# A change to a kernel

A Trainium2 kernel in raw Bass. Each change is traced through the code before it is run; then its result is given, and at the end why.

## The reference

~~~python
import numpy as np
import jax
import jax.numpy as jnp
def _softmax(x, axis=-1):
    return jax.nn.softmax(x, axis=axis)
def _gelu(x):
    return jax.nn.gelu(x, approximate=True)
def _silu(x):
    return jax.nn.silu(x)
def _sigmoid(x):
    return jax.nn.sigmoid(x)
def _layernorm(x, axis=-1, eps=1e-05):
    m = jnp.mean(x, axis=axis, keepdims=True)
    v = jnp.var(x, axis=axis, keepdims=True)
    return (x - m) / jnp.sqrt(v + eps)
def _scatter_add(tgt, idx, src, axis=0):
    return tgt.at[idx].add(src)
def _segment_sum(src, seg, n):
    return jax.ops.segment_sum(src, seg, n)
kernel_name = 'mk_adj_resnorm_d1_adj_r2_32e0d1'
def setup_inputs(seed: int=0):
    np.random.seed(seed)
    _w = jnp.asarray
    def _rec_inputs():
        import jax
        import jax.numpy as jnp
        _gk = jax.random.key(seed)
        x = -8.776e-05 + 1 * jax.random.normal(jax.random.fold_in(_gk, 1), (8192, 128), jnp.float32)
        _a = jax.random.bernoulli(jax.random.fold_in(_gk, 2), 0.000244141, (8192, 8192))
        _a = jnp.logical_or(_a, jnp.eye(8192, dtype=bool))
        _af = _a.astype(jnp.float32)
        _af = _af * jax.random.uniform(jax.random.fold_in(_gk, 3), (8192, 8192), jnp.float32, 0.05, 1)
        adj = _af
        return (x, adj)
    x, adj = _rec_inputs()
    def _L0_gnn_setup():
        import jax, jax.numpy as jnp
        import numpy as np
        N = 10000
        D = 128
        F = 128
        K = F // 8
        key = jax.random.key(seed)
        k1, k2, k3, k4, k5 = jax.random.split(key, 5)
        h = jax.random.normal(k1, (N, D), dtype=jnp.float32)
        adj = jax.random.uniform(k2, (N, N), dtype=jnp.float32)
        W1 = jax.random.normal(k3, (D, K), dtype=jnp.float32) * 0.05
        W2 = jax.random.normal(k4, (K, D, F), dtype=jnp.float32) * 0.05
        b = jax.random.normal(k5, (K, F), dtype=jnp.float32) * 0.05
        return {'h': h, 'adj': adj, 'W1': W1, 'W2': W2, 'b': b}
    _L0_gnn_all = _L0_gnn_setup()
    _L0_gnn_in = {k: v for k, v in _L0_gnn_all.items() if k in ('W1', 'W2', 'b')}
    del _L0_gnn_all
    return {'x': x, 'adj': adj, 'L0_gnn_W1': _L0_gnn_in['W1'], 'L0_gnn_W2': _L0_gnn_in['W2'], 'L0_gnn_b': _L0_gnn_in['b']}
def reference(x, adj, L0_gnn_W1, L0_gnn_W2, L0_gnn_b):
    import jax
    import jax.numpy as jnp
    def _L0_gnn_ref(h, adj, W1, W2, b):
        import jax, jax.numpy as jnp
        import numpy as np
        N = 10000
        D = 128
        F = 128
        K = F // 8
        node = h @ W1
        hw = jnp.einsum('nc,kcf->nkf', h, W2)
        x = jnp.einsum('nk,nkf->nf', node, hw)
        x = adj @ x
        x = x + node @ b
        return jax.nn.relu(x)
    x = _layernorm(x + _L0_gnn_ref(x, adj, L0_gnn_W1, L0_gnn_W2, L0_gnn_b), axis=-1)
    return x
_drawn_inputs = setup_inputs
def setup_inputs(seed=0):
    import zlib
    import numpy as np
    out = dict(_drawn_inputs(seed))
    spreads = {}
    factors = {}
    for name, (base, spread) in spreads.items():
        noise = np.random.default_rng([zlib.crc32(name.encode()), seed]).standard_normal(out[name].shape)
        drawn = base * np.exp(spread * noise) if base else spread * noise
        out[name] = jnp.asarray(drawn.astype(out[name].dtype))
    for name, factor in factors.items():
        out[name] = (out[name] * factor).astype(out[name].dtype)
    return out
~~~

## The kernel

This version passes the check below.

~~~python
from contextlib import ExitStack
import concourse.bass as bass
from concourse import mybir
F32 = mybir.dt.float32
F32R = mybir.dt.float32r
ALU = mybir.AluOpType
ACT = mybir.ActivationFunctionType
P = 128
SQ = 32
NG = P // SQ
ROWS = 512
RG = ROWS // SQ
QT = ROWS // P
COLS = 1024
GC = COLS // NG
TC = COLS // P
HT = TC // 2
SPLIT = 5
LOP = 4
NATIVE = TC - SPLIT
ARING = 4
TRING = 2
SRING = 8
EPS = 1e-05
def graph_norm_kernel(nc, x, adj, W1, W2, b, out):
    N, D = x.shape
    K, _, F = W2.shape
    CH = N // COLS
    NB = N // ROWS
    KB = 512 // F
    KG = K // KB
    ORDER = (0, 2, 1, 3)
    KA = K // 2
    KV = K - KA
    SUMS = 2
    FOLDS = 2
    assert D == P and F == P and N % COLS == 0 and NB % 2 == 0
    assert KG == len(ORDER) and KA == 8 and LOP == SPLIT - 1
    assert (SPLIT * CH) % SRING == 0 and CH % ARING == 0 and CH % TRING == 0
    adj_v = adj.rearrange("(n r i) (c g j) -> n c g i r j", r=RG, i=SQ, c=CH, g=NG)
    x_cols = x.rearrange("(c g t i) d -> c g i t d", g=NG, t=TC, i=SQ)
    x_rows = x.rearrange("(n q p) d -> n p q d", q=QT, p=P)
    out_rows = out.rearrange("(n q p) d -> n p q d", q=QT, p=P)
    node_dram = nc.dram_tensor("node_transposed", [K, N], F32).ap()
    node_store_v = node_dram.rearrange("k (c g h i) -> c h k g i", g=NG, h=2, i=HT * SQ)
    node_load_v = node_dram.rearrange("k (n i) -> n k i", i=ROWS)
    with ExitStack() as ctx:
        def sem(name):
            return ctx.enter_context(nc.semaphore(name))
        def sb(name, shape, dtype=F32, scope=ctx):
            return scope.enter_context(nc.sbuf_tensor(name, shape, dtype))
        a_ring = sb("a_ring", [P, ARING, RG, GC])
        mix_hi = sb("mix_hi", [P, CH, SPLIT, F], F32R)
        mix_lo = sb("mix_lo", [P, CH, SPLIT, F], F32R)
        mix_f32 = sb("mix_f32", [P, CH, NATIVE, F])
        b_sb = sb("b_sb", [K, F])
        ones = sb("ones", [P, P])
        ident = sb("ident", [P, P])
        eps_sb = sb("eps_sb", [P, 1])
        nodeT = sb("nodeT", [K, 2, NG, HT * SQ])
        node_blk = sb("node_blk", [K, 2, ROWS])
        x_blk = sb("x_blk", [P, 2, QT, D])
        relu_sb = sb("relu_sb", [P, ROWS])
        y_sb = sb("y_sb", [P, QT, F])
        o_sb = sb("o_sb", [P, QT, F])
        stats = sb("stats", [P, QT, 6])
        mv = sb("mv", [P, QT, 2])
        std = sb("std", [P, QT])
        rstd = sb("rstd", [P, QT])
        with ExitStack() as early:
            w2_hi = sb("w2_hi", [P, K, F], F32R, early)
            w2_lo = sb("w2_lo", [P, K, F], F32R, early)
            w1_sb = sb("w1_sb", [P, K], scope=early)
            xc = sb("xc", [P, 2, HT, D], scope=early)
            xT = sb("xT", [P, 2, HT, P], scope=early)
            xT_hi = sb("xT_hi", [P, 2, HT, P], F32R, early)
            xT_lo = sb("xT_lo", [P, 2, HT, P], F32R, early)
            node = sb("node", [P, 2, HT, K], scope=early)
            scaled = sb("scaled", [P, 2, KA, F], scope=early)
            w2_sb = scaled[:].rearrange("p s k f -> p (s k) f")
            folded_sum = sb("folded_sum", [P, 2, 2, F], scope=early)
            part = sb("part", [P, 2, 2, F], scope=early)
            mix_raw = sb("mix_raw", [P, SPLIT, F], scope=early)
        hi_ring = sb("hi_ring", [P, SRING, ROWS], F32R)
        lo_ring = sb("lo_ring", [P, SRING, ROWS], F32R)
        t_ring = [sb(f"t_ring{s}", [P, TC, ROWS]) for s in reversed(range(TRING))][::-1]
        bank = [ctx.enter_context(nc.psum_tensor(f"bank{i}", [P, 512], F32)) for i in range(7)]
        acc = bank[0:2]
        prod = bank[0:4]
        turned_x = bank[4]
        node_ps = bank[5]
        nodeT_ps = bank[6]
        turned_o = bank[6]
        w1_in = sem("w1_in")
        w2_in = sem("w2_in")
        ones_set = sem("ones_set")
        ident_set = sem("ident_set")
        w2_hi_done = sem("w2_hi_done")
        w2_lo_done = sem("w2_lo_done")
        x_in = [sem(f"x_in{h}") for h in range(2)]
        x_turned = sem("x_turned")
        xT_copied = sem("xT_copied")
        xT_hi_done = sem("xT_hi_done")
        xT_lo_done = sem("xT_lo_done")
        node_done = sem("node_done")
        nodeT_copied = sem("nodeT_copied")
        node_copied = sem("node_copied")
        node_stored = [sem(f"node_stored{h}") for h in range(2)]
        prod_done = sem("prod_done")
        scaled_done = sem("scaled_done")
        folded = sem("folded")
        added = sem("added")
        summed = sem("summed")
        mix_lo_done = sem("mix_lo_done")
        mix_hi_done = sem("mix_hi_done")
        a_in = [sem(f"a_in{s}") for s in range(ARING)]
        transposed = sem("transposed")
        hi_done = sem("hi_done")
        lo_pool = sem("lo_pool")
        lo_dve = sem("lo_dve")
        native_used = sem("native_used")
        split_used = sem("split_used")
        node_in = [sem(f"node_in{s}") for s in range(2)]
        xb_in = [sem(f"xb_in{s}") for s in range(2)]
        acc_done = sem("acc_done")
        relu_done = sem("relu_done")
        o_turned = sem("o_turned")
        y_done = sem("y_done")
        stats_done = sem("stats_done")
        mv_done = sem("mv_done")
        std_done = sem("std_done")
        rstd_done = sem("rstd_done")
        normed = sem("normed")
        out_stored = sem("out_stored")
        UPC = 2
        def load_adj(eng, blk, c, groups):
            s = c % ARING
            for g in groups:
                eng.dma_start(a_ring[SQ * g:SQ * (g + 1), s], adj_v[blk, c, g]).then_inc(a_in[s], 16)
        def load_x_chunk(eng, c):
            for h in range(2):
                for g in range(NG):
                    eng.dma_start(xc[SQ * g:SQ * (g + 1), h],
                                  x_cols[c, g, :, HT * h:HT * (h + 1), :]).then_inc(x_in[h], 16)
        def next_chunk(blk, c):
            return (blk, c + ARING) if c + ARING < CH else (blk + 1, c + ARING - CH)
        TILES = TC * CH
        block = ctx.enter_context(nc.Block())
        @block.sync
        def _(sp):
            load_x_chunk(sp, 0)
            sp.dma_start(w1_sb[:], W1).then_inc(w1_in, 16)
            sp.dma_start(w2_sb, W2.rearrange("k c f -> c k f")).then_inc(w2_in, 16)
            sp.dma_start(b_sb[:], b).then_inc(w2_in, 16)
            def store_node(c, h):
                sp.wait_ge(nodeT_copied, 2 * c + h + 1)
                sp.dma_start(node_store_v[c, h], nodeT[:, h]).then_inc(node_stored[h], 16)
            def turn_over(c):
                sp.wait_ge(x_turned, 2 * c)
                load_x_chunk(sp, c)
                for h in range(2):
                    store_node(c - 1, h)
            turn_over(1)
            for c in range(ARING):
                load_adj(sp, 0, c, (0, 1))
            with sp.Fori(2, CH) as c:
                turn_over(c)
            for h in range(2):
                store_node(CH - 1, h)
            for h in range(2):
                sp.wait_ge(node_stored[h], 16 * CH)
            def store_out(blk):
                sp.wait_ge(normed, blk + 1)
                sp.dma_start(out_rows[blk], o_sb[:]).then_inc(out_stored, 16)
            def step(blk, par, first, last):
                for c in range(CH):
                    if not (last and c + ARING >= CH):
                        sp.wait_ge(transposed, UPC * (CH * blk + c + 1))
                        load_adj(sp, *next_chunk(blk, c), (0, 1))
                    if c == 0:
                        if not first:
                            sp.wait_ge(acc_done, blk - 1)
                        sp.dma_start(node_blk[:, par], node_load_v[blk]).then_inc(node_in[par], 16)
                    if c == 3:
                        if not first:
                            sp.wait_ge(y_done, blk - 1)
                        sp.dma_start(x_blk[:, par], x_rows[blk]).then_inc(xb_in[par], 16)
                    if c == CH - 1 and not (first and par == 0):
                        store_out(blk - 1)
            for par in range(2):
                step(par, par, True, False)
            with sp.Fori(1, NB // 2 - 1) as pair:
                for par in range(2):
                    step(2 * pair + par, par, False, False)
            for par in range(2):
                step(NB - 2 + par, par, False, par == 1)
            store_out(NB - 1)
            sp.wait_ge(out_stored, 16 * NB)
        @block.gpsimd
        def _(pool):
            nc.gpsimd.memset(eps_sb[:], EPS)
            nc.gpsimd.memset(ones[:], 1.0).then_inc(ones_set, 1)
            pool.wait_ge(ones_set, 1)
            nc.gpsimd.affine_select(out=ident[:], in_=ones[:], compare_op=ALU.is_equal, fill=0.0, base=0,
                                    pattern=[[-1, P]], channel_multiplier=1).then_inc(ident_set, 1)
            def lo_of_x(c, h, first):
                u = 2 * c + h
                pool.wait_ge(xT_hi_done, u + 1)
                if not first:
                    pool.wait_ge(prod_done, KG * HT * (u - 1))
                nc.gpsimd.tensor_tensor(xT_lo[:, h], xT[:, h], xT_hi[:, h], ALU.subtract).then_inc(xT_lo_done, 1)
            def fold(c, t, first):
                tile = TC * c + t
                par = t % 2
                sc = scaled[:, par]
                pool.wait_ge(scaled_done, KA * (tile + 1))
                nc.gpsimd.tensor_tensor(sc[:, 0:4], sc[:, 0:4], sc[:, 4:8], ALU.add).then_inc(folded, 1)
                pool.wait_ge(folded, FOLDS * tile + 1)
                if not (first and t < 2):
                    pool.wait_ge(summed, SUMS * (tile - 1))
                nc.gpsimd.tensor_tensor(folded_sum[:, par], sc[:, 0:2], sc[:, 2:4], ALU.add).then_inc(folded, 1)
            def lo_of_mix(c, t0, t1):
                pool.wait_ge(mix_hi_done, c + 1)
                nc.gpsimd.tensor_tensor(mix_lo[:, c, t0:t1], mix_raw[:, t0:t1], mix_hi[:, c, t0:t1],
                                        ALU.subtract).then_inc(mix_lo_done, 1)
            def fold_chunk(c, first, last):
                for t in range(TC):
                    if t % HT == 1 and not (last and t > HT):
                        h = 1 - t // HT
                        lo_of_x(c + t // HT, h, first and h == 1)
                    fold(c, t, first)
                    if t == TC - 2:
                        lo_of_mix(c, 0, 2)
                lo_of_mix(c, 2, SPLIT)
            lo_of_x(0, 0, True)
            fold_chunk(0, True, False)
            with pool.Fori(1, CH - 1) as c:
                fold_chunk(c, False, False)
            fold_chunk(CH - 1, False, True)
            pool.wait_ge(summed, SUMS * TILES)
            pool.wait_ge(mix_lo_done, 2 * CH)
            def step(blk):
                for c in range(CH):
                    for t in range(LOP):
                        u = CH * blk + c
                        i = SPLIT * u + t
                        s = (SPLIT * c + t) % SRING
                        pool.wait_ge(hi_done, i + 1)
                        if not (isinstance(i, int) and i < SRING):
                            pool.wait_ge(split_used, i - SRING + 1)
                        nc.gpsimd.tensor_tensor(lo_ring[:, s], t_ring[c % TRING][:, t], hi_ring[:, s],
                                                ALU.subtract).then_inc(lo_pool, 1)
            step(0)
            with pool.Fori(1, NB) as blk:
                step(blk)
        @block.scalar
        def _(act):
            def copy_x(c, h, first):
                u = 2 * c + h
                act.wait_ge(x_turned, u + 1)
                if not first:
                    act.wait_ge(prod_done, KG * HT * (u - 1))
                    act.wait_ge(xT_lo_done, u - 1)
                nc.scalar.copy(xT[:, h].rearrange("p t n -> p (t n)"), turned_x[:]).then_inc(xT_copied, 1)
            def hi_of_x(c, h):
                act.wait_ge(xT_copied, 2 * c + h + 1)
                nc.scalar.copy(xT_hi[:, h], xT[:, h]).then_inc(xT_hi_done, 1)
            def copy_node(c, h, first):
                u = 2 * c + h
                act.wait_ge(node_done, u + 1)
                if not first:
                    act.wait_ge(scaled_done, KA * HT * (u - 1))
                    act.wait_ge(added, KV * HT * (u - 1))
                nc.scalar.copy(node[:, h].rearrange("p t k -> p (t k)"),
                               node_ps[:, 0:HT * K]).then_inc(node_copied, 1)
            def copy_nodeT(c, h, first):
                act.wait_ge(node_done, 2 * c + h + 1)
                if not first:
                    act.wait_ge(node_stored[h], 16 * c)
                nc.scalar.copy(nodeT[:, h].rearrange("k g (t i) -> k t g i", t=HT),
                               nodeT_ps[0:K, :].rearrange("k (t g i) -> k t g i", t=HT, g=NG)
                               ).then_inc(nodeT_copied, 1)
            def hi_of_mix(c):
                act.wait_ge(summed, SUMS * (TC * c + SPLIT))
                nc.scalar.copy(mix_hi[:, c], mix_raw[:]).then_inc(mix_hi_done, 1)
            def scale_bank(c, t, q, first):
                tile = TC * c + t
                h, par = t // HT, t % 2
                if t % HT == 0:
                    act.wait_ge(node_copied, 2 * c + h + 1)
                if first and t == 0:
                    act.wait_ge(w2_lo_done, KG)
                if not (first and t < 2):
                    act.wait_ge(folded, FOLDS * (tile - 1))
                act.wait_ge(prod_done, KG * tile + ORDER.index(q) + 1)
                for k in range(KB * q, KB * (q + 1)):
                    nc.scalar.activation(scaled[:, par, k], prod[q][:, F * (k % KB):F * (k % KB + 1)],
                                         ACT.Copy, scale=node[:, h, t % HT, k:k + 1]).then_inc(scaled_done, 1)
            def scale_chunk(c, first, last):
                for t in range(TC):
                    scale_bank(c, t, 0, first)
                    h = 1 - t // HT
                    nxt = (c + t // HT, h)
                    more = not (last and h == 0)
                    other = first and h == 1
                    if more and t % HT == 1:
                        hi_of_x(*nxt)
                    if more and t % HT == 2:
                        copy_node(*nxt, other)
                    if more and t % HT == 3:
                        copy_nodeT(*nxt, other)
                    scale_bank(c, t, 1, first)
                    if more and t % HT == 0:
                        copy_x(*nxt, other)
                    if t == SPLIT + 1:
                        hi_of_mix(c)
            copy_x(0, 0, True)
            hi_of_x(0, 0)
            act.wait_ge(w2_in, 32)
            for q in ORDER:
                nc.scalar.copy(w2_hi[:, KB * q:KB * (q + 1)], w2_sb[:, KB * q:KB * (q + 1)]).then_inc(w2_hi_done, 1)
            copy_node(0, 0, True)
            copy_nodeT(0, 0, True)
            scale_chunk(0, True, False)
            for c in range(ARING):
                load_adj(act, 0, c, (2, 3))
            with act.Fori(1, CH - 1) as c:
                scale_chunk(c, False, False)
            scale_chunk(CH - 1, False, True)
            act.wait_ge(summed, SUMS * TILES)
            act.wait_ge(mix_lo_done, 2 * CH)
            def relu(blk, par):
                act.wait_ge(acc_done, blk + 1)
                act.wait_ge(o_turned, blk)
                nc.scalar.activation(relu_sb[:], acc[par][:], ACT.Relu).then_inc(relu_done, 1)
            def deviation(blk):
                act.wait_ge(mv_done, QT * (blk + 1))
                act.wait_ge(rstd_done, blk)
                nc.scalar.activation(std[:], mv[:, :, 1], ACT.Sqrt, bias=eps_sb[:]).then_inc(std_done, 1)
            def step(blk, par, first, last):
                for c in range(CH):
                    u = CH * blk + c
                    act.wait_ge(transposed, UPC * (u + 1))
                    if not (last and c + ARING >= CH):
                        load_adj(act, *next_chunk(blk, c), (2, 3))
                    for t in range(SPLIT):
                        i = SPLIT * u + t
                        s = (SPLIT * c + t) % SRING
                        if not (isinstance(i, int) and i < SRING):
                            act.wait_ge(split_used, i - SRING + 1)
                        nc.scalar.copy(hi_ring[:, s], t_ring[c % TRING][:, t]).then_inc(hi_done, 1)
                    if c == 1 and not (first and par == 0):
                        relu(blk - 1, 1 - par)
                    if c == 4 and not (first and par == 0):
                        deviation(blk - 1)
            for par in range(2):
                step(par, par, True, False)
            with act.Fori(1, NB // 2 - 1) as pair:
                for par in range(2):
                    step(2 * pair + par, par, False, False)
            for par in range(2):
                step(NB - 2 + par, par, False, par == 1)
            relu(NB - 1, 1)
            deviation(NB - 1)
        @block.vector
        def _(dve):
            def transpose(u, c, h):
                if not (isinstance(u, int) and u < TRING):
                    if h == 1:
                        dve.wait_ge(hi_done, SPLIT * (u - TRING + 1))
                        dve.wait_ge(lo_pool, LOP * (u - TRING + 1))
                        dve.wait_ge(lo_dve, u - TRING + 1)
                    else:
                        dve.wait_ge(native_used, u - TRING + 1)
                tiles = slice(SPLIT, TC) if h == 0 else slice(0, SPLIT)
                src = a_ring[:, c % ARING].rearrange("p r (t i) -> p t r i", i=SQ)[:, tiles]
                nc.vector.transpose(t_ring[c % TRING][:, tiles].rearrange("p t (r i) -> p t r i", i=SQ), src
                                    ).then_inc(transposed, 1)
            def combine(c, t, first):
                tile = TC * c + t
                h, par = t // HT, t % 2
                if not (first and t < 2):
                    dve.wait_ge(summed, SUMS * (tile - 1))
                for n in range(KV):
                    k = KA + n
                    if k % KB == 0:
                        dve.wait_ge(prod_done, KG * tile + ORDER.index(k // KB) + 1)
                    if not (first and t == 0 and n < 2):
                        dve.wait_ge(added, KV * tile + n - 1)
                    src = prod[k // KB][:, F * (k % KB):F * (k % KB + 1)]
                    factor = node[:, h, t % HT, k:k + 1]
                    dst = part[:, par, n % 2]
                    if n < 2:
                        ins = nc.vector.tensor_scalar(dst, src, factor, None, ALU.mult)
                    else:
                        ins = nc.vector.scalar_tensor_tensor(out=dst, in0=src, scalar=factor, in1=dst,
                                                             op0=ALU.mult, op1=ALU.add)
                    ins.then_inc(added, 1)
                    if not (first and t == 0):
                        last_c, last_t = (c, t - 1) if t else (c - 1, TC - 1)
                        if n == KB - 1:
                            join(last_c, last_t)
                        if n == KB + 1:
                            complete(last_c, last_t)
            def join(c, t):
                tile = TC * c + t
                dve.wait_ge(added, KV * (tile + 1))
                dve.wait_ge(folded, FOLDS * (tile + 1))
                nc.vector.tensor_tensor(part[:, t % 2], part[:, t % 2], folded_sum[:, t % 2],
                                        ALU.add).then_inc(summed, 1)
            def complete(c, t):
                dve.wait_ge(summed, SUMS * (TC * c + t) + 1)
                dst = mix_raw[:, t] if t < SPLIT else mix_f32[:, c, t - SPLIT]
                nc.vector.tensor_tensor(dst, part[:, t % 2, 0], part[:, t % 2, 1], ALU.add).then_inc(summed, 1)
            def combine_chunk(c, first, last):
                for t in range(TC):
                    if t % HT == 0:
                        dve.wait_ge(node_copied, 2 * c + t // HT + 1)
                    if t == 1 and not first:
                        dve.wait_ge(mix_lo_done, 2 * c)
                    combine(c, t, first)
                    if last and t in (2, 5):
                        if t == 2:
                            dve.wait_ge(a_in[0], 16 * NG)
                        transpose(0, 0, t // 3)
            for n, q in enumerate(ORDER):
                dve.wait_ge(w2_hi_done, n + 1)
                w = slice(KB * q, KB * (q + 1))
                nc.vector.tensor_tensor(w2_lo[:, w], w2_sb[:, w], w2_hi[:, w], ALU.subtract).then_inc(w2_lo_done, 1)
            combine_chunk(0, True, False)
            with dve.Fori(1, CH - 1) as c:
                combine_chunk(c, False, False)
            combine_chunk(CH - 1, False, True)
            join(CH - 1, TC - 1)
            complete(CH - 1, TC - 1)
            dve.wait_ge(summed, SUMS * TILES)
            dve.wait_ge(mix_lo_done, 2 * CH)
            def lo_part(u, c):
                i = SPLIT * u + LOP
                s = (SPLIT * c + LOP) % SRING
                dve.wait_ge(hi_done, i + 1)
                if not (isinstance(i, int) and i < SRING):
                    dve.wait_ge(split_used, i - SRING + 1)
                nc.vector.tensor_tensor(lo_ring[:, s], t_ring[c % TRING][:, LOP], hi_ring[:, s],
                                        ALU.subtract).then_inc(lo_dve, 1)
            def finish(pair, par, stage):
                blk = 2 * pair + par
                if stage == 0:
                    dve.wait_ge(o_turned, blk + 1)
                    dve.wait_ge(xb_in[par], 16 * (pair + 1))
                    nc.vector.tensor_tensor(y_sb[:].rearrange("p q f -> p (q f)"), turned_o[:],
                                            x_blk[:, par].rearrange("p q f -> p (q f)"), ALU.add
                                            ).then_inc(y_done, 1)
                if stage == 1:
                    dve.wait_ge(y_done, blk + 1)
                    for q in range(QT):
                        nc.vector.bn_stats(stats[:, q], y_sb[:, q]).then_inc(stats_done, 1)
                if stage == 2:
                    for q in range(QT):
                        nc.vector.bn_aggr(mv[:, q], stats[:, q]).then_inc(mv_done, 1)
                if stage == 3:
                    dve.wait_ge(std_done, blk + 1)
                    nc.vector.reciprocal(rstd[:], std[:]).then_inc(rstd_done, 1)
                if stage == 4:
                    dve.wait_ge(rstd_done, blk + 1)
                    dve.wait_ge(out_stored, 16 * blk)
                    for q in range(QT):
                        ins = nc.vector.tensor_scalar(o_sb[:, q], y_sb[:, q], mv[:, q, 0:1],
                                                      rstd[:, q:q + 1], ALU.subtract, ALU.mult)
                    ins.then_inc(normed, 1)
            def before_variances(blk):
                dve.wait_ge(stats_done, QT * (blk + 1))
                dve.wait_ge(std_done, blk)
            STAGE_AT = {8: 0, 9: 1, 10: 2, 12: 3, 14: 4}
            def step(pair, par, first):
                blk = 2 * pair + par
                for c in range(CH):
                    u = CH * blk + c
                    early = first and c == 0
                    dve.wait_ge(a_in[c % ARING], 16 * NG * (CH // ARING * blk + c // ARING + 1))
                    for h in range(2):
                        stage = STAGE_AT.get(UPC * c + h)
                        if stage == 2 and not first:
                            before_variances(blk - 1)
                        if not early:
                            transpose(u, c, h)
                        if stage is not None and not first:
                            finish(pair - 1 + par, 1 - par, stage)
                    if not (first and c == 0):
                        lo_part(u - 1, (c - 1) % CH)
            for par in range(2):
                step(0, par, par == 0)
            with dve.Fori(1, NB // 2) as pair:
                for par in range(2):
                    step(pair, par, False)
            lo_part(NB * CH - 1, CH - 1)
            for stage in range(5):
                if stage == 2:
                    before_variances(NB - 1)
                finish(NB // 2 - 1, 1, stage)
        @block.tensor
        def _(pe):
            def turn_x(c, h):
                u = 2 * c + h
                pe.wait_ge(x_in[h], 16 * NG * (c + 1))
                pe.wait_ge(xT_copied, u)
                for t in range(HT):
                    ins = nc.tensor.transpose(turned_x[:, P * t:P * (t + 1)], xc[:, h, t], ident[:])
                ins.then_inc(x_turned, 1)
            def make_node(c, h):
                u = 2 * c + h
                pe.wait_ge(xT_copied, u + 1)
                pe.wait_ge(node_copied, u)
                pe.wait_ge(nodeT_copied, u)
                nc.tensor.matmul(nodeT_ps[0:K, :], w1_sb[:], xT[:, h].rearrange("p t n -> p (t n)"),
                                 start=True, stop=True)
                for t in range(HT):
                    ins = nc.tensor.matmul(node_ps[:, K * t:K * (t + 1)], xT[:, h, t], w1_sb[:],
                                           start=True, stop=True)
                ins.then_inc(node_done, 1)
            def products(c, t, first):
                h = t // HT
                if t % HT == 0:
                    pe.wait_ge(xT_hi_done, 2 * c + h + 1)
                    pe.wait_ge(xT_lo_done, 2 * c + h + 1)
                hi, lo = xT_hi[:, h, t % HT], xT_lo[:, h, t % HT]
                for n, q in enumerate(ORDER):
                    if first and t == 0:
                        pe.wait_ge(w2_lo_done, n + 1)
                    elif q < KG // 2:
                        pe.wait_ge(scaled_done, KA * (TC * c + t - 1) + KB * (q + 1))
                    else:
                        pe.wait_ge(added, KV * (TC * c + t - 1) + KB * (q - KG // 2 + 1))
                    w = slice(KB * q, KB * (q + 1))
                    w_hi = w2_hi[:, w].rearrange("p k f -> p (k f)")
                    w_lo = w2_lo[:, w].rearrange("p k f -> p (k f)")
                    nc.tensor.matmul(prod[q][:], lo, w_hi, start=True, stop=False)
                    nc.tensor.matmul(prod[q][:], hi, w_lo, start=False, stop=False)
                    nc.tensor.matmul(prod[q][:], hi, w_hi, start=False, stop=True).then_inc(prod_done, 1)
            def mix_chunk(c, first, last):
                for t in range(TC):
                    products(c, t, first)
                    h = 1 - t // HT
                    if not (last and h == 0):
                        if t % HT == 0:
                            turn_x(c + t // HT, h)
                        if t % HT == 1:
                            make_node(c + t // HT, h)
            pe.wait_ge(ident_set, 1)
            turn_x(0, 0)
            pe.wait_ge(w1_in, 16)
            make_node(0, 0)
            mix_chunk(0, True, False)
            with pe.Fori(1, CH - 1) as c:
                mix_chunk(c, False, False)
            mix_chunk(CH - 1, False, True)
            pe.wait_ge(summed, SUMS * TILES)
            pe.wait_ge(mix_lo_done, 2 * CH)
            def turn_result(blk):
                pe.wait_ge(relu_done, blk + 1)
                pe.wait_ge(y_done, blk)
                for q in range(QT):
                    ins = nc.tensor.transpose(turned_o[:, P * q:P * (q + 1)], relu_sb[:, P * q:P * (q + 1)],
                                              ident[:])
                ins.then_inc(o_turned, 1)
            def step(pair, par, first):
                blk = 2 * pair + par
                if not first:
                    pe.wait_ge(relu_done, blk - 1)
                sums = acc[par][:]
                for c in range(CH):
                    u = CH * blk + c
                    pe.wait_ge(transposed, UPC * u + 1)
                    for t in range(SPLIT, TC):
                        ins = nc.tensor.matmul(sums, mix_f32[:, c, t - SPLIT], t_ring[c % TRING][:, t],
                                               start=(c == 0 and t == SPLIT), stop=False)
                    ins.then_inc(native_used, 1)
                    for t in range(SPLIT):
                        s = (SPLIT * c + t) % SRING
                        pe.wait_ge(hi_done, SPLIT * u + t + 1)
                        if t < LOP:
                            pe.wait_ge(lo_pool, LOP * u + t + 1)
                        else:
                            pe.wait_ge(lo_dve, u + 1)
                        nc.tensor.matmul(sums, mix_lo[:, c, t], hi_ring[:, s], start=False, stop=False)
                        nc.tensor.matmul(sums, mix_hi[:, c, t], lo_ring[:, s], start=False, stop=False)
                        nc.tensor.matmul(sums, mix_hi[:, c, t], hi_ring[:, s], start=False, stop=False
                                         ).then_inc(split_used, 1)
                    if c == 1 and not (first and par == 0):
                        turn_result(blk - 1)
                pe.wait_ge(node_in[par], 16 * (pair + 1))
                nc.tensor.matmul(sums, b_sb[:], node_blk[:, par], start=False, stop=True
                                 ).then_inc(acc_done, 1)
            for par in range(2):
                step(0, par, True)
            with pe.Fori(1, NB // 2) as pair:
                for par in range(2):
                    step(pair, par, False)
            turn_result(NB - 1)
def kernel(x, adj, L0_gnn_W1, L0_gnn_W2, L0_gnn_b):
    import numpy as np
    import concourse.bacc as bacc
    from concourse.bass_utils import run_bass_kernel_spmd
    nc = bacc.Bacc("TRN2", target_bir_lowering=False, num_devices=1)
    arrays = {"x": x, "adj": adj, "W1": L0_gnn_W1, "W2": L0_gnn_W2, "b": L0_gnn_b}
    arrays = {name: np.ascontiguousarray(a) for name, a in arrays.items()}
    ins = [nc.dram_tensor(name, a.shape, mybir.dt.from_np(a.dtype), kind="ExternalInput").ap()
           for name, a in arrays.items()]
    out = nc.dram_tensor("out", x.shape, F32, kind="ExternalOutput").ap()
    graph_norm_kernel(nc, *ins, out)
    return run_bass_kernel_spmd(nc, [arrays], core_ids=[0]).results[0]["out"]
~~~

## The check

Each version is built for the chip and then run in the instruction-level simulator with its race detector on. The run must end, and the outputs must be finite and agree with the reference within bounds. A version can fail by a data race, a semaphore race, a deadlock, NaN or inf, wrong values, a read of memory that it has not written, or a refusal by the build. The simulator fills memory that was never written with NaN and refuses most reads of bytes that still belong to an earlier tile.

## Change 1, to the kernel above

~~~diff
--- before.py
+++ after.py
@@ -35,6 +35,8 @@
     SUMS = 2
     FOLDS = 2
     assert D == P and F == P and N % COLS == 0 and NB % 2 == 0
+    TERMS = 3
+    assert TERMS * K <= P and 2 * K == SQ and TC * K == P
     assert KG == len(ORDER) and KA == 8 and LOP == SPLIT - 1
     assert (SPLIT * CH) % SRING == 0 and CH % ARING == 0 and CH % TRING == 0
     adj_v = adj.rearrange("(n r i) (c g j) -> n c g i r j", r=RG, i=SQ, c=CH, g=NG)
@@ -42,7 +44,7 @@
     x_rows = x.rearrange("(n q p) d -> n p q d", q=QT, p=P)
     out_rows = out.rearrange("(n q p) d -> n p q d", q=QT, p=P)
     node_dram = nc.dram_tensor("node_transposed", [K, N], F32).ap()
-    node_store_v = node_dram.rearrange("k (c g h i) -> c h k g i", g=NG, h=2, i=HT * SQ)
+    node_store_v = node_dram.rearrange("k (c g t i) -> c t k g i", g=NG, t=TC, i=SQ)
     node_load_v = node_dram.rearrange("k (n i) -> n k i", i=ROWS)
     with ExitStack() as ctx:
         def sem(name):
@@ -53,12 +55,14 @@
         mix_hi = sb("mix_hi", [P, CH, SPLIT, F], F32R)
         mix_lo = sb("mix_lo", [P, CH, SPLIT, F], F32R)
         mix_f32 = sb("mix_f32", [P, CH, NATIVE, F])
-        b_sb = sb("b_sb", [K, F])
+        b_sb = sb("b_sb", [TERMS * K, F])
+        b_parts = sb("b_parts", [TERMS * K, F], F32R)
         ones = sb("ones", [P, P])
         ident = sb("ident", [P, P])
         eps_sb = sb("eps_sb", [P, 1])
-        nodeT = sb("nodeT", [K, 2, NG, HT * SQ])
-        node_blk = sb("node_blk", [K, 2, ROWS])
+        nodeT = sb("nodeT", [TC * K, P])
+        node_blk = sb("node_blk", [TERMS * K, ROWS])
+        node_parts = sb("node_parts", [TERMS * K, ROWS], F32R)
         x_blk = sb("x_blk", [P, 2, QT, D])
         relu_sb = sb("relu_sb", [P, ROWS])
         y_sb = sb("y_sb", [P, QT, F])
@@ -93,6 +97,9 @@
         turned_o = bank[6]
         w1_in = sem("w1_in")
         w2_in = sem("w2_in")
+        b_in = sem("b_in")
+        b_hi_done = sem("b_hi_done")
+        b_lo_done = sem("b_lo_done")
         ones_set = sem("ones_set")
         ident_set = sem("ident_set")
         w2_hi_done = sem("w2_hi_done")
@@ -103,9 +110,10 @@
         xT_hi_done = sem("xT_hi_done")
         xT_lo_done = sem("xT_lo_done")
         node_done = sem("node_done")
+        node_turned = sem("node_turned")
         nodeT_copied = sem("nodeT_copied")
         node_copied = sem("node_copied")
-        node_stored = [sem(f"node_stored{h}") for h in range(2)]
+        node_stored = sem("node_stored")
         prod_done = sem("prod_done")
         scaled_done = sem("scaled_done")
         folded = sem("folded")
@@ -120,7 +128,9 @@
         lo_dve = sem("lo_dve")
         native_used = sem("native_used")
         split_used = sem("split_used")
-        node_in = [sem(f"node_in{s}") for s in range(2)]
+        node_in = sem("node_in")
+        node_hi_done = sem("node_hi_done")
+        node_lo_done = sem("node_lo_done")
         xb_in = [sem(f"xb_in{s}") for s in range(2)]
         acc_done = sem("acc_done")
         relu_done = sem("relu_done")
@@ -132,6 +142,8 @@
         rstd_done = sem("rstd_done")
         normed = sem("normed")
         out_stored = sem("out_stored")
+        TURN_AT = 3
+        NODE_AT = 3
         UPC = 2
         def load_adj(eng, blk, c, groups):
             s = c % ARING
@@ -151,24 +163,24 @@
             load_x_chunk(sp, 0)
             sp.dma_start(w1_sb[:], W1).then_inc(w1_in, 16)
             sp.dma_start(w2_sb, W2.rearrange("k c f -> c k f")).then_inc(w2_in, 16)
-            sp.dma_start(b_sb[:], b).then_inc(w2_in, 16)
-            def store_node(c, h):
-                sp.wait_ge(nodeT_copied, 2 * c + h + 1)
-                sp.dma_start(node_store_v[c, h], nodeT[:, h]).then_inc(node_stored[h], 16)
+            for term in range(TERMS):
+                sp.dma_start(b_sb[K * term:K * (term + 1)], b).then_inc(b_in, 16)
+            def store_node(c):
+                sp.wait_ge(nodeT_copied, c + 1)
+                for t in range(TC):
+                    sp.dma_start(node_store_v[c, t], nodeT[K * t:K * (t + 1)].rearrange(
+                        "k (g i) -> k g i", g=NG)).then_inc(node_stored, 16)
             def turn_over(c):
                 sp.wait_ge(x_turned, 2 * c)
                 load_x_chunk(sp, c)
-                for h in range(2):
-                    store_node(c - 1, h)
+                store_node(c - 1)
             turn_over(1)
             for c in range(ARING):
                 load_adj(sp, 0, c, (0, 1))
             with sp.Fori(2, CH) as c:
                 turn_over(c)
-            for h in range(2):
-                store_node(CH - 1, h)
-            for h in range(2):
-                sp.wait_ge(node_stored[h], 16 * CH)
+            store_node(CH - 1)
+            sp.wait_ge(node_stored, 16 * TC * CH)
             def store_out(blk):
                 sp.wait_ge(normed, blk + 1)
                 sp.dma_start(out_rows[blk], o_sb[:]).then_inc(out_stored, 16)
@@ -178,9 +190,9 @@
                         sp.wait_ge(transposed, UPC * (CH * blk + c + 1))
                         load_adj(sp, *next_chunk(blk, c), (0, 1))
                     if c == 0:
-                        if not first:
-                            sp.wait_ge(acc_done, blk - 1)
-                        sp.dma_start(node_blk[:, par], node_load_v[blk]).then_inc(node_in[par], 16)
+                        sp.wait_ge(node_lo_done, blk)
+                        for term in range(TERMS):
+                            sp.dma_start(node_blk[K * term:K * (term + 1)], node_load_v[blk]).then_inc(node_in, 16)
                     if c == 3:
                         if not first:
                             sp.wait_ge(y_done, blk - 1)
@@ -233,6 +245,9 @@
                         lo_of_mix(c, 0, 2)
                 lo_of_mix(c, 2, SPLIT)
             lo_of_x(0, 0, True)
+            pool.wait_ge(b_hi_done, 1)
+            rest = slice(K * (TERMS - 1), K * TERMS)
+            nc.gpsimd.tensor_tensor(b_parts[rest], b_sb[rest], b_parts[rest], ALU.subtract).then_inc(b_lo_done, 1)
             fold_chunk(0, True, False)
             with pool.Fori(1, CH - 1) as c:
                 fold_chunk(c, False, False)
@@ -250,6 +265,10 @@
                             pool.wait_ge(split_used, i - SRING + 1)
                         nc.gpsimd.tensor_tensor(lo_ring[:, s], t_ring[c % TRING][:, t], hi_ring[:, s],
                                                 ALU.subtract).then_inc(lo_pool, 1)
+                    if c == NODE_AT:
+                        pool.wait_ge(node_hi_done, blk + 1)
+                        nc.gpsimd.tensor_tensor(node_parts[0:K], node_blk[0:K], node_parts[0:K],
+                                                ALU.subtract).then_inc(node_lo_done, 1)
             step(0)
             with pool.Fori(1, NB) as blk:
                 step(blk)
@@ -269,17 +288,16 @@
                 u = 2 * c + h
                 act.wait_ge(node_done, u + 1)
                 if not first:
+                    if h == 0:
+                        act.wait_ge(node_turned, c)
                     act.wait_ge(scaled_done, KA * HT * (u - 1))
                     act.wait_ge(added, KV * HT * (u - 1))
                 nc.scalar.copy(node[:, h].rearrange("p t k -> p (t k)"),
                                node_ps[:, 0:HT * K]).then_inc(node_copied, 1)
-            def copy_nodeT(c, h, first):
-                act.wait_ge(node_done, 2 * c + h + 1)
-                if not first:
-                    act.wait_ge(node_stored[h], 16 * c)
-                nc.scalar.copy(nodeT[:, h].rearrange("k g (t i) -> k t g i", t=HT),
-                               nodeT_ps[0:K, :].rearrange("k (t g i) -> k t g i", t=HT, g=NG)
-                               ).then_inc(nodeT_copied, 1)
+            def copy_nodeT(c):
+                act.wait_ge(node_turned, c + 1)
+                act.wait_ge(node_stored, 16 * TC * c)
+                nc.scalar.copy(nodeT[:], nodeT_ps[:, 0:P]).then_inc(nodeT_copied, 1)
             def hi_of_mix(c):
                 act.wait_ge(summed, SUMS * (TC * c + SPLIT))
                 nc.scalar.copy(mix_hi[:, c], mix_raw[:]).then_inc(mix_hi_done, 1)
@@ -307,8 +325,8 @@
                         hi_of_x(*nxt)
                     if more and t % HT == 2:
                         copy_node(*nxt, other)
-                    if more and t % HT == 3:
-                        copy_nodeT(*nxt, other)
+                    if t == TURN_AT + 1:
+                        copy_nodeT(c)
                     scale_bank(c, t, 1, first)
                     if more and t % HT == 0:
                         copy_x(*nxt, other)
@@ -316,11 +334,12 @@
                         hi_of_mix(c)
             copy_x(0, 0, True)
             hi_of_x(0, 0)
-            act.wait_ge(w2_in, 32)
+            act.wait_ge(w2_in, 16)
             for q in ORDER:
                 nc.scalar.copy(w2_hi[:, KB * q:KB * (q + 1)], w2_sb[:, KB * q:KB * (q + 1)]).then_inc(w2_hi_done, 1)
             copy_node(0, 0, True)
-            copy_nodeT(0, 0, True)
+            act.wait_ge(b_in, 16 * TERMS)
+            nc.scalar.copy(b_parts[:], b_sb[:]).then_inc(b_hi_done, 1)
             scale_chunk(0, True, False)
             for c in range(ARING):
                 load_adj(act, 0, c, (2, 3))
@@ -351,6 +370,10 @@
                         nc.scalar.copy(hi_ring[:, s], t_ring[c % TRING][:, t]).then_inc(hi_done, 1)
                     if c == 1 and not (first and par == 0):
                         relu(blk - 1, 1 - par)
+                    if c == NODE_AT:
+                        act.wait_ge(node_in, 16 * TERMS * (blk + 1))
+                        act.wait_ge(acc_done, blk)
+                        nc.scalar.copy(node_parts[:], node_blk[:]).then_inc(node_hi_done, 1)
                     if c == 4 and not (first and par == 0):
                         deviation(blk - 1)
             for par in range(2):
@@ -511,13 +534,15 @@
                 u = 2 * c + h
                 pe.wait_ge(xT_copied, u + 1)
                 pe.wait_ge(node_copied, u)
-                pe.wait_ge(nodeT_copied, u)
-                nc.tensor.matmul(nodeT_ps[0:K, :], w1_sb[:], xT[:, h].rearrange("p t n -> p (t n)"),
-                                 start=True, stop=True)
                 for t in range(HT):
                     ins = nc.tensor.matmul(node_ps[:, K * t:K * (t + 1)], xT[:, h, t], w1_sb[:],
                                            start=True, stop=True)
                 ins.then_inc(node_done, 1)
+            def turn_node(c):
+                pe.wait_ge(node_copied, 2 * c + 2)
+                pe.wait_ge(nodeT_copied, c)
+                nc.tensor.transpose(nodeT_ps[:, 0:P], node[:].rearrange("p h t k -> p (h t k)"), ident[:]
+                                    ).then_inc(node_turned, 1)
             def products(c, t, first):
                 h = t // HT
                 if t % HT == 0:
@@ -546,6 +571,8 @@
                             turn_x(c + t // HT, h)
                         if t % HT == 1:
                             make_node(c + t // HT, h)
+                    if t == TURN_AT:
+                        turn_node(c)
             pe.wait_ge(ident_set, 1)
             turn_x(0, 0)
             pe.wait_ge(w1_in, 16)
@@ -554,6 +581,7 @@
             with pe.Fori(1, CH - 1) as c:
                 mix_chunk(c, False, False)
             mix_chunk(CH - 1, False, True)
+            pe.wait_ge(b_lo_done, 1)
             pe.wait_ge(summed, SUMS * TILES)
             pe.wait_ge(mix_lo_done, 2 * CH)
             def turn_result(blk):
@@ -588,9 +616,8 @@
                                          ).then_inc(split_used, 1)
                     if c == 1 and not (first and par == 0):
                         turn_result(blk - 1)
-                pe.wait_ge(node_in[par], 16 * (pair + 1))
-                nc.tensor.matmul(sums, b_sb[:], node_blk[:, par], start=False, stop=True
-                                 ).then_inc(acc_done, 1)
+                pe.wait_ge(node_lo_done, blk + 1)
+                nc.tensor.matmul(sums, b_parts[:], node_parts[:], start=False, stop=True).then_inc(acc_done, 1)
             for par in range(2):
                 step(0, par, True)
             with pe.Fori(1, NB // 2) as pair:
~~~

### Trace

1. The hunks in order. Constants: N=8192, K=16, CH=8, NB=16, TC=8, HT=4, KA=KV=8, KG=4.
- `TERMS = 3`; the asserts read 48<=128, 32==32, 128==128.
- `node_store_v` becomes `c t k g i`.
- `b_sb` [48,128], new `b_parts` [48,128] F32R, `nodeT` [128,128], `node_blk` [48,512] single-buffered, new `node_parts` [48,512] F32R.
- New semaphores `b_in`, `b_hi_done`, `b_lo_done`, `node_turned`, `node_hi_done`, `node_lo_done`; `node_stored` and `node_in` become single.
- `TURN_AT = 3`, `NODE_AT = 3`.
- SP: three loads of `b`; eight stores per chunk from `nodeT`; three loads of `node_blk` per block behind `node_lo_done`.
- Pool: subtracts into `b_parts[32:48]` and `node_parts[0:16]`.
- ACT: `copy_node` waits on `node_turned`; `copy_nodeT(c)` at t=4; `w2_in` 16; copies into `b_parts` and `node_parts`.
- PE: the `nodeT_ps` matmul and its `nodeT_copied` wait go; `turn_node` transposes `node` into bank 6; the final matmul takes `b_parts`, `node_parts`.

2. Space per partition. `b_parts` adds 512 B, `nodeT` drops from 4096 B to 512 B, `node_blk` drops from 4096 B to 2048 B, `node_parts` adds 2048 B. The total falls by 3072 B.

3. Layout. `node[:]` as `p (h t k)` has 2·4·16 = 128 columns, column (4h+t)·16+k. After the transpose, partition 16t'+k holds term k of tile t', with columns p = 32g+i. `x_cols` puts row c·1024+g·256+t'·32+i on partition 32g+i, and `node_store_v` indexes columns `(c g t i)` the same way. Source and destination are both [16,4,32], and the columns agree.

4. Algebra. `b_parts` rows are b_hi, b_hi, b_lo; `node_parts` rows are n_lo, n_hi, n_hi. The contraction over 48 partitions gives b_hi·n_lo + b_hi·n_hi + b_lo·n_hi, the same three terms as the other splits. Output is [128,512] fp32, one bank.

5. Legality. Both subtracts have all operands in SBUF, starting together at partition 32 and at partition 0. Both matmul operands are F32R at partition 0. The new matmul has `start=False` in a group opened by `start=(c == 0 and t == SPLIT)`. The Trainium skill, PSUM — Partial Sum Buffer, notes that float32r matmuls force the full column group, which fits a 128-partition output. `nodeT[K*t:K*(t+1)]` at partition 16 is a DMA operand only.

6. Does `turn_node(c)` read the right `node`? It waits `node_copied >= 2c+2`. ACT copies (0,0) in the prologue, (c,1) at t=2 and (c+1,0) at t=6, so the count is 2 after (0,1) and 16 after (7,1): c=0 needs 2, c=7 needs 16. Half 0 is overwritten at t=6 by `copy_node(c+1, 0)`, which waits `node_turned >= c+1`, the transpose of chunk c. The prologue call has `first` true and skips it.

7. Half 1 has no such wait. `copy_node(c, 1)` at t=2 overwrites what `turn_node(c-1)` read. It waits `node_done >= 2c+2`, raised by the last matmul of `make_node(c, 1)`, issued on PE after `turn_node(c-1)`. The Trainium skill, TensorE: Matmul & The Clock Gate, states that a transpose is a matmul and that matmuls start and end in program order. There is also an explicit chain: ACT passed `node_turned >= c` in `copy_node(c, 0)` at t=6 of chunk c-1 and in `copy_nodeT(c-1)`, both earlier in its stream. For c=1, `copy_node(1,0)` has `other` false since h=0, so the wait applies.

8. Bank 6 and `nodeT`. `turn_node(c)` waits `nodeT_copied >= c`, so copy c-1 has finished reading the bank. `copy_nodeT(c)` waits `node_turned >= c+1` and `node_stored >= 128c`. Stores of chunk c start only after `nodeT_copied >= c+1`, so at most 8c stores are issued when 128c is awaited: the count is the full total. The final 16·8·8 = 1024 is the full total too.

9. The removed `pe.wait_ge(nodeT_copied, u)` guarded bank 6 during phase 1, and step 8 covers that. Did it also guard the first `turn_result(0)`, which writes `turned_o` = bank 6 after `copy_nodeT(7)` reads it? `turn_result(0)` runs in block 1 and waits `relu_done >= 1`. That relu waits `acc_done >= 1`, which follows `node_lo_done >= 1`, `node_hi_done >= 1`, `node_in >= 48`. SP issues those loads after `node_stored >= 1024`, which follows `nodeT_copied >= 8`. The chain holds through completions.

10. Phase-1 deadlock? PE at t=3 of chunk c needs `copy_node(c,1)`, which ACT runs at t=2 after `scale_bank(c,2,0)`; its waits are `node_done` from PE t=1 and counts from half u-2. ACT's `copy_nodeT(c)` at t=4 needs stores c-1. SP issues them in `turn_over(c)` after `x_turned >= 2c`; `turn_x(c,0)` gives count 2c+1 at t=4 of chunk c-1, so 2c is reached earlier, at `turn_x(c-1,1)`. `store_node(c-1)` needs `nodeT_copied >= c`, from ACT t=4 of chunk c-1. SP now blocks there before `turn_over(c+1)` loads x for chunk c+1, which PE needs at t=4 of chunk c; that is a chunk later. With c=1: load x(1), wait for `copy_nodeT(0)`, which needs only products(0,4) and `turn_node(0)`. No cycle forms.

11. `w2_in` now counts one DMA, so 16 is its total. `b_in` 48 is the total of three loads. ACT writes all 48 rows of `b_parts` before Pool's `b_hi_done` wait passes; PE waits `b_lo_done >= 1` before phase 2, which covers both writes. Pool's stall precedes `fold_chunk(0)`, and ACT's copy precedes `scale_chunk(0)` and needs nothing from Pool after `lo_of_x(0,0)`.

12. Single-buffered `node_blk`. SP at c=0 of block blk waits `node_lo_done >= blk`: Pool's subtract of blk-1 is complete, and it waited `node_hi_done >= blk`, so ACT's read is complete as well. For blk=0 the wait is 0. ACT waits `node_in >= 48(blk+1)`: 48, 432 at blk=8, 768 at blk=15. Loads of blk+1 need `node_lo_done >= blk+1`, so no later DMA fills the count.

13. `node_parts`. ACT's write waits `acc_done >= blk`, the matmul of blk-1 that read it; that matmul waited `node_lo_done >= blk`, which also orders Pool's earlier write. Pool waits `node_hi_done >= blk+1`; PE waits `node_lo_done >= blk+1`. The dropped `acc_done` wait on SP is unneeded since PE no longer reads `node_blk`.

14. Phase-2 deadlock? ACT at c=3 needs the loads SP issues at c=0, behind `transposed` for chunk (blk,0) and Pool's c=3 of blk-1, both earlier. `acc_done >= blk` was already passed by `relu(blk-1)` at c=1. Pool at c=3 waits on ACT's c=3 copy, which follows hi copies needing `split_used` up to index 19-8+1 = 12 of the block, fed by Pool's c=2 work. PE needs `node_lo_done` only after c=7.

15. Forecast. No fault follows from the printed lines. The riskiest new accesses are ACT's overwrite of `node` under `turn_node`, closed by `act.wait_ge(node_turned, c)`, and the reuse of `node_parts`, closed by `act.wait_ge(acc_done, blk)`. What remains is the builder's treatment of a 48-row F32R operand in a group of 128-row matmuls, which the Trainium skill does not say; the printed lines show nothing illegal. A pass is expected.

Verdict before the run: it passes the check (chance of passing: 80 in 100).

### Result

The version failed with a data race.

~~~text
RaceCondition: Serialization hazard (Pool instruction with Q7 core 2 reading SBUF partitions 32-47 then Pool instruction with Q7 core 0 reading SBUF partitions 32-47): the earlier instruction is Pool instruction #9 and engine Pool is only synchronized with Pool instructions through #8 when the current instruction issues; two Q7 cores both reading, or both writing, the same 16 SBUF partitions at the same time can corrupt data and hang the Pool engine (seen on trn2 hardware). Make the Pool engine wait for the earlier instruction's completion before it issues the current one.
Earlier instruction:
I-613 :  PL TensorTensor wait:S[xT_hi_done]>=1 out=[dt.float32r@xT_lo_set:[[1024, 128], [1, 512]]] in=[dt.float32@xT_set:[[1024, 128], [1, 512]], dt.float32r@xT_hi_set:[[1024, 128], [1, 512]]] op=AluOpType.subtract  update:S[xT_lo_done]++1
Current instruction:
I-615 :  PL TensorTensor wait:S[b_hi_done]>=1 out=[dt.float32r@b_parts_set+4096:[[128, 16], [1, 128]]] in=[dt.float32@b_sb_set+4096:[[128, 16], [1, 128]], dt.float32r@b_parts_set+4096:[[128, 16], [1, 128]]] op=AluOpType.subtract  update:S[b_lo_done]++1
~~~

## Trying a fix

The message pairs two neighbours in Pool's stream. I-613 is `lo_of_x(0, 0, True)`, starting at partition 0, so Q7 core 2 reads partitions 32-47. I-615 is the new subtract on `b_parts[rest]`, where `rest` is 32 to 48; cores count from that start, so core 0 reads the same partitions. Its only wait, `b_hi_done` at 1, orders ACT's copy and says nothing of I-613's completion. The line `rest = slice(K * (TERMS - 1), K * TERMS)` set it off. Pool needs `xT_lo_done` at 1 first. The same slip follows: `fold(0, 0)` starts at partition 0 and waits for `scaled_done`, which never depends on `b_lo_done`. Waits on both sides keep the row layout. `node_parts[0:K]` starts at partition 0, so its core mapping agrees with its neighbours.

~~~diff
--- before.py
+++ after.py
@@ -246,7 +246,9 @@
                 lo_of_mix(c, 2, SPLIT)
             lo_of_x(0, 0, True)
+            pool.wait_ge(xT_lo_done, 1)
             pool.wait_ge(b_hi_done, 1)
             rest = slice(K * (TERMS - 1), K * TERMS)
             nc.gpsimd.tensor_tensor(b_parts[rest], b_sb[rest], b_parts[rest], ALU.subtract).then_inc(b_lo_done, 1)
+            pool.wait_ge(b_lo_done, 1)
             fold_chunk(0, True, False)
             with pool.Fori(1, CH - 1) as c:
~~~

The first wait completes I-613 before the offset subtract, and the second completes that subtract before any fold. Both counts are raised by instructions already issued on Pool, and no later increment can precede either wait, so neither a deadlock nor a semaphore race arises. No space changes. The remaining risk is a second fault behind this early stop, in the node transpose, the stores or the 48-row final matmul; their counts and chains hold when recounted. Chance of passing: 87 in 100.

The patched version passed the check.

The run confirms the repair in the check, not on a chip, where the patched version was not run. The patch cures the fault: Pool now waits for `lo_of_x(0, 0, True)` before the subtract and for the subtract before `fold(0, 0)`. Pool instructions give up any overlap at these two borders; the layout and the whole change stay. No run tested either wait alone, so the need for the second rests on the code.

## Why change 1 failed

The deciding rule comes from the message: two Q7 cores must not both read, or both write, the same 16 partitions at once, so a completion wait has to stand between such instructions. The Trainium skill, GPSIMD Engine Reference, states that consecutive Pool instructions are no barrier between cores. Before the change every Pool compute instruction started at partition 0, so each core kept its own partitions.

The message reports corruption and hangs on trn2; this kernel was not run on a chip.

The trace in hindsight. Step 5 closed the new Pool instruction on legality alone: "Both subtracts have all operands in SBUF, starting together at partition 32 and at partition 0." Step 11 looked at its position only for deadlock: "ACT's copy precedes `scale_chunk(0)` and needs nothing from Pool after `lo_of_x(0,0)`".

No step compared the subtract with its neighbours on Pool. The printed code showed the first Pool instruction starting above partition 0, placed between instructions on all 128 partitions, with no wait for a Pool instruction's completion on either side. So the forecast in step 15, "No fault follows from the printed lines", was false.

A slip in step 14: 12 is a count of `split_used`, so the last index is 11. The 48-row F32R matmul doubted in step 15 stands in the patched version.

To carry over. When a change adds a GPSIMD instruction whose operands start at a different partition from those of the Pool instructions around it, look for partitions that different Q7 cores would both read or both write. Where there are any, check that a wait orders the completion of the earlier instruction before the issue of the later one, on both sides of the new instruction, even when they touch different tensors.
